# A change to a kernel

A Trainium2 kernel in raw Bass. Each change is traced through the code before it is run; then its result is given, and at the end why.

## The inputs

The reference program's inputs, by name, type and shape:

~~~text
x: float32 [8, 100, 512]
ctx_2048: float32 [8, 361, 512]
mask_BxSxS2_ff0: float32 [8, 100, 361]
L0_xattn_decay: float32 []
L0_xattn_W_in: float32 [512, 512]
L0_xattn_b_in: float32 [512]
L0_xattn_W_out: float32 [512, 512]
L0_xattn_b_out: float32 [512]
L0_xattn_gamma: float32 [512]
L0_xattn_beta: float32 [512]
L0_ffn_w1: float32 [2048, 512]
L0_ffn_w2: float32 [512, 2048]
L0_ffn_gamma: float32 [512]
L1_xattn_wq: float32 [512, 512]
L1_xattn_bq: float32 [512]
L1_xattn_wk: float32 [512, 512]
L1_xattn_bk: float32 [512]
L1_xattn_wv: float32 [512, 512]
L1_xattn_bv: float32 [512]
L1_xattn_wo: float32 [512, 512]
L1_xattn_bo: float32 [512]
L1_ffn_gate_w: float32 [8, 512]
L1_ffn_gate_b: float32 [8]
L1_ffn_bias: float32 [8]
L1_ffn_w1: float32 [8, 352, 512]
L1_ffn_b1: float32 [8, 352]
L1_ffn_w2: float32 [8, 512, 352]
L1_ffn_b2: float32 [8, 512]
~~~

## The kernel

This version passes the check below. Parts that the changes do not touch are left out, as marked.

~~~python
from contextlib import ExitStack
import concourse.bass as bass
from concourse import mybir
ALU = mybir.AluOpType
ACT = mybir.ActivationFunctionType
AX = mybir.AxisListType
F32 = mybir.dt.float32
F32R = mybir.dt.float32r
BF16 = mybir.dt.bfloat16
FP8 = mybir.dt.float8e4
I32 = mybir.dt.int32
B, S, D = 8, 100, 512
T = 361
P = 128
KC = D // P
NT = 3
TC = -(-T // NT)
TP = 364
HEADS, HD = 16, 32
HPC = P // HD
VW = HEADS * HD
FF = 2048
FC = FF // P
NW = 4
WP = D * FF // P // NW
E, EH = 8, 352
EC = P
EHP = 3 * EC
TOPK = 2
NBLK = (B * S * TOPK + E * (P - 1)) // P
ZW = D + E + 8
C_TOK = D + E
LN_EPS, RMS_EPS = 1e-5, 1e-6
MAGIC = 1.5 * 2.0 ** 23
QMAX = 127.0
def block_kernel(nc, x, ctxT, mask, decay, win, b_in, wout, b_out, gamma0, beta0, w1, w2, gammaf,
                 wq, bq, wk, bk, wv, bv, wo, bo, gate_w, gate_b, gate_bias, ew1, eb1, ew2, out):
    with ExitStack() as whole:
        def sb(stack, name, shape, dt=F32):
            return stack.enter_context(nc.sbuf_tensor(name, shape, dt))
        sems = {}
        def sem(name):
            if name not in sems:
                sems[name] = whole.enter_context(nc.semaphore(name))
            return sems[name]
# ... lines 46 to 49 left out
        def after(count):
            return count + 1
        summ_dram = nc.dram_tensor("summary_rows", [B, D], F32, kind="Internal").ap()
        slots_in = nc.dram_tensor("slots_in", [NBLK * P, ZW], F32, kind="Internal").ap()
        sums_out = nc.dram_tensor("sums_out", [B * S + P, D], F32, kind="Internal").ap()
        swo_dram = nc.dram_tensor("wo_scales", [D], F32, kind="Internal").ap()
        CT = sb(whole, "CT", [P, B, KC * TP])
        VS = sb(whole, "VS", [P, B * NT * VW])
        XR = sb(whole, "XR", [P, B, D])
        ident = sb(whole, "ident", [P, P])
        identb = sb(whole, "identb", [P, P], BF16)
        ones = sb(whole, "ones", [P, P])
        before = sb(whole, "before", [P, P])
        zeros = sb(whole, "zeros", [P, ZW // 2])
        cols = sb(whole, "cols", [P, 48])
        ps = whole.enter_context(nc.psum_tensor("ps", [P, 8, 512], F32))
        def vs(b):
            return VS[:, bass.ds(b * (NT * VW), NT * VW)]
        a = ExitStack()
        wkH, wkL = sb(a, "wkH", [P, KC, D], F32R), sb(a, "wkL", [P, KC, D], F32R)
# ... lines 70 to 97 left out
        def stage(i):
            at = 2 * NT * VW + (i % NW) * WP
            return VS[:, at:at + WP]
        bb = ExitStack()
        staging = ExitStack()
        wst = sb(staging, "wst", [P, 2, KC, D])
        wstb = sb(staging, "wstb", [P, 2, KC, D], BF16)
        qn = sb(bb, "qn", [P, 2, KC, S])
        maskS = sb(bb, "maskS", [P, 2, T + 1])
        sN = sb(bb, "sN", [P, HPC, TP])
        pE = sb(bb, "pE", [P, HPC, NT * TC + 1])
        pT = sb(bb, "pT", [P, 2 * KC, NT, S])
        sums, oTs = sb(bb, "sums", [P, 2, HEADS]), sb(bb, "oTs", [P, KC, S])
        nmx = sb(bb, "nmx", [P, HEADS])
        oN = sb(bb, "oN", [P, D])
        oQb = sb(bb, "oQb", [P, D], BF16)
        oQT = sb(bb, "oQT", [P, KC, S], BF16)
        g2 = sb(bb, "g2", [P, D])
        xq2b = sb(bb, "xq2b", [P, D], BF16)
        xq2T = sb(bb, "xq2T", [P, KC, S], BF16)
        xbo = sb(bb, "xbo", [P, D])
        y2 = sb(bb, "y2", [P, D])
        sxB = sb(bb, "sxB", [P, S])
        t1 = sb(bb, "qt", [P, KC, S])
        swqB, bqB = sb(bb, "swqB", [P, KC, S]), sb(bb, "bqB", [P, KC, S])
        bvB, boB, swoB = sb(bb, "bvB", [P, D]), sb(bb, "boB", [P, D]), sb(bb, "swoB", [P, D])
        wqT = sb(bb, "wqT", [P, 2, KC, D], BF16)
        wsm = sb(bb, "wsm", [P, 4, 2, KC])
        bqS = sb(bb, "bqS", [P, KC])
        st6b, mvb = sb(bb, "st6b", [P, 6]), sb(bb, "mvb", [P, 2])
        tb = sb(bb, "tb", [P, 24])
        rinv = sb(bb, "rinv", [P, HEADS])
        bb.close()
        staging.close()
        cc = ExitStack()
        z, zT = sb(cc, "z", [P, B, ZW]), sb(cc, "zT", [P, 2, KC, S])
        st6c, mvc = sb(cc, "st6c", [P, B, 6]), sb(cc, "mvc", [P, B, 2])
        rsc = sb(cc, "rsc", [P, 2, B])
        gwT, gbB = sb(cc, "gwT", [P, KC, E]), sb(cc, "gbB", [P, 2, E])
        sc, sc2, cand = (sb(cc, n_, [P, B, E]) for n_ in ("sc", "sc2", "cand"))
        hot = sb(cc, "hot", [P, 3, B, E])
        best = sb(cc, "best", [P, 2, B])
        first_ = sb(cc, "first", [P, 2, B])
        iot = sb(cc, "iot", [P, B, E])
        gate = sb(cc, "gate", [P, 4, B])
# ... lines 143 to 154 left out
        C_MAGIC, C_NMAGIC, C_HALF, C_DEC, C_K, C_SUM = 0, 1, 2, 3, 4, 5
        C_EXP = 6
        def batches(eng, body):
            body(0, 0, 0, True, False)
            with eng.Fori(0, B // 2 - 1) as it:
                body(it * 2 + 1, 1, it, False, False)
                body(it * 2 + 2, 0, it + 1, False, False)
            body(B - 1, 1, B // 2 - 1, False, True)
        def passes(eng, body):
            with eng.Fori(0, B - 1) as b:
                body(b, False)
            body(B - 1, True)
        def blocks(body):
            for s in range(NBLK + 1):
                body(s, s % 2, s // 2)
        def started(s):
            return s > 0
        def within(s, ahead):
            return s + ahead < NBLK
        def block_expert(engine, s):
            return nc.values_load(blk_x[0:1, bass.ds(s, 1)], engines=[engine], min_val=0, max_val=E - 1,
                                  skip_runtime_bounds_check_because="it is a count held to E - 1 when made")
        def chain(eng, name, per):
            class Chain:
                def turn(self, t):
                    self.base, self.k = t * per, 0
                def __call__(self, ins, by_itself=False):
                    self.k += 1
                    ins.then_inc(sem(name), 1)
                    if by_itself:
                        alone(eng, (name, self.base + self.k))
                    else:
                        eng.wait_ge(sem(name), self.base + self.k)
                def end(self):
                    assert self.k == per, (name, self.k)
            return Chain()
        TURN = 2
        def groups_mixed(groups):
            return groups + 2
        def behind(b, i, first):
            if i >= 0:
                return b, i
            return None if first else (b - 1, i + HEADS)
        def read_by_heads(eng, b):
            for r in range(HPC):
                eng.wait_ge(sem(f"score{r}"), after((b + 1) * KC))
        def alone(eng, *waits):
            for name, v in waits:
                eng.wait_ge(sem(name), v)
            eng.sem_inc(sem("gone_on"), 1)
        block = whole.enter_context(nc.Block())
        @block.sync
        def _(sp):
# ... lines 208 to 230 left out
            for i in range(NBLK // 4):
                sp.dma_start(slots_in[i * 4 * P:(i + 1) * 4 * P].rearrange("(p r) (q c) -> p (r q) c", r=4, q=2),
                             zeros[:].unsqueeze(1).to_broadcast([P, 8, ZW // 2])).then_inc(sem("slots_zero"), 16)
            sp.wait_ge(sem("summ_ready"), 1)
            sp.dma_start(summ_dram, summ).then_inc(sem("scratch_out"), 16)
# ... lines 236 to 252 left out
            def expert_loads(b, j, more):
                if more:
                    sp.wait_ge(sem("mask_used"), b + 1)
                    sp.dma_start(maskS[0:S, j, 0:T], mask[b + 2]).then_inc(sem(f"mask_in{j}"), 16)
                read_by_heads(sp, b)
                sp.dma_start(CT[:, b, 0:KC * EH], ew1[b]).then_inc(sem("experts_in"), 16)
                sp.wait_ge(sem("mixed"), groups_mixed((b + 1) * KC))
                sp.dma_start(vs(b)[0:EC, 0:3 * D], ew2[b]).then_inc(sem("experts_in"), 16)
            with sp.Fori(0, B // 2 - 1) as it:
# ... lines 262 to 272 left out
            def load_block(s):
                sp.dma_start(xin[:, s % 2], slots_in[s * P:(s + 1) * P]).then_inc(sem(f"x_in{s % 2}"), 16)
# ... lines 275 to 284 left out
        def _(g):
            n = [0]
            def step(ins):
                n[0] += 1
                ins.then_inc(sem("pool_setup"), 1)
                g.wait_ge(sem("pool_setup"), n[0])
# ... lines 291 to 300 left out
            def rsqrt(dst, src, tmp, eps, tag, count, width=1):
                g.tensor_scalar(tmp, src, eps, None, ALU.add).then_inc(sem(tag + "_t"), 1)
                g.wait_ge(sem(tag + "_t"), count)
                half = cols[0:S, C_HALF:C_HALF + 1]
                half = half if width == 1 else half.to_broadcast([S, width])
                return g.tensor_tensor(dst, tmp, half, ALU.pow)
            g.wait_ge(sem("mv_all"), B)
            rsqrt(rs0[0:S, :], mv0[0:S, :, 1], rs0[0:S, :], LN_EPS, "rs_all", 1, B).then_inc(sem("rs_all"), 1)
            def norms(b):
# ... lines 310 to 321 left out
                g.tensor_tensor(tk[0:S, 7:8], tk[0:S, 3:4], tk[0:S, 6:7], ALU.mult).then_inc(sem("uscale"), 1)
            def body(b, last):
                alone(g, ("h_round", b + 1), ("t2", after(b * 2)))
                g.tensor_scalar(hq[0:S, FF // 2:], h[0:S, FF // 2:], -MAGIC, 1.0, ALU.add, ALU.mult)\
                 .then_inc(sem("hq1"), 1)
                if not last:
                    norms(b + 1)
            g.wait_ge(sem("vec_in"), 64)
# ... lines 330 to 333 left out
            g.wait_ge(sem("a_done"), 4)
            for i in range(HPC):
                g.memset(pE[0:S, i, T:NT * TC + 1], 0.0).then_inc(sem("pool_setup"), 1)
            def rstd_b(b):
                alone(g, ("mvB", b + 1))
                rsqrt(tb[0:S, 1:2], mvb[0:S, 1:2], tb[0:S, 0:1], LN_EPS, "rsB_t", b + 1).then_inc(sem("rsB"), 1)
            def norm_x(b):
                alone(g, ("rsB", b + 1), ("xq2b", b))
                g.tensor_scalar(g2[0:S], XR[0:S, b, :], mvb[0:S, 0:1], tb[0:S, 1:2], ALU.subtract, ALU.mult)\
                 .then_inc(sem("normed"), 1)
            def scale_q(b, j):
                g.wait_ge(sem("q_taken"), b + 1)
                g.tensor_tensor(t1[:], t1[:], swqB[:], ALU.mult).then_inc(sem("q_scaled"), 1)
                g.wait_ge(sem("q_scaled"), b + 1)
                g.tensor_tensor(qn[:, j], t1[:], bqB[:], ALU.add).then_inc(sem("q_ready"), 1)
            def with_bo(b):
                g.wait_ge(sem("x3"), after(b))
                g.tensor_tensor(xbo[0:S], XR[0:S, b, :], boB[0:S], ALU.add).then_inc(sem("xbo"), 1)
            def add_bv(b):
                g.wait_ge(sem("o_norm"), after(b + 1))
                g.tensor_tensor(oN[0:S], oN[0:S], bvB[0:S], ALU.add).then_inc(sem("o_biased"), 1)
            def x_out(b):
                g.wait_ge(sem("y2"), b + 1)
                g.wait_ge(sem("xbo"), b + 1)
                g.tensor_tensor(XR[0:S, b, :], y2[0:S], xbo[0:S], ALU.add).then_inc(sem("x3"), 1)
            def body(b, j, u, first, last):
                if not last:
                    rstd_b(b + 1)
                    norm_x(b + 1)
                if not first:
                    with_bo(b - 1)
                    add_bv(b - 1)
                if not last:
                    scale_q(b + 1, 1 - j)
                if not first:
                    x_out(b - 1)
            rstd_b(0)
            norm_x(0)
            scale_q(0, 0)
            g.wait_ge(sem("bvo_in"), 48)
            for b in range(B):
                body(b, b % 2, b // 2, b == 0, b == B - 1)
            with_bo(B - 1)
            add_bv(B - 1)
            x_out(B - 1)
            g.wait_ge(sem("x3"), after(B))
            g.tensor_copy(cols[:, 20:21], cols[:, 1:2]).then_inc(sem("b_done"), 1)
            g.wait_ge(sem("b_done"), 4)
            g.iota(iot[:], [[0, B], [1, E]], base=0, channel_multiplier=0, allow_small_or_imprecise_dtypes=True)\
             .then_inc(sem("c_setup"), 1)
            g.iota(blk_no[:], [[1, NBLK], [0, E]], base=0, channel_multiplier=0, allow_small_or_imprecise_dtypes=True)\
             .then_inc(sem("c_setup"), 1)
            for j in range(2):
                g.memset(hs[:, j, EH:EH + 1], 1.0).then_inc(sem("c_setup"), 1)
                g.memset(hs[:, j, EH + 1:EHP], 0.0).then_inc(sem("c_setup"), 1)
            g.iota(z[0:S, :, C_TOK:ZW], [[S, B], [0, ZW - C_TOK]], base=1, channel_multiplier=1,
# ... lines 390 to 410 left out
        def _(act):
            act.wait_ge(sem("biases_in"), 48)
            act.activation(cols[:, C_EXP:C_EXP + 1], cols[:, C_DEC:C_DEC + 1], ACT.Exp, scale=-1.0)\
               .then_inc(sem("decay_exp"), 1)
            act.wait_ge(sem("stage_in0"), 16)
            act.copy(wkH[:].rearrange("p k n -> p (k n)"), stage(0)).then_inc(sem("wkvH"), 1)
            act.wait_ge(sem("stage_in1"), 16)
            act.copy(wvH[:].rearrange("p k n -> p (k n)"), stage(1)).then_inc(sem("wkvH"), 1)
            act.wait_ge(sem("consts"), 1)
            def high_context(b):
                act.copy(cxH[:].rearrange("p k t -> p (k t)"), CT[:, b, :]).then_inc(sem("cxH"), 1)
            for w in range(2):
                for c in range(NW):
                    slot = (2 + c) % NW
                    act.wait_ge(sem(f"stage_in{slot}"), 16 * (w + 1 + (slot < 2)))
                    if w + c:
                        act.wait_ge(sem("abs_sum"), NW * w + c)
                    act.activation(hq[:, 0:WP], stage(slot), ACT.Abs, accum_out=asum[:, w, c:c + 1])\
                       .then_inc(sem("abs_sum"), 1)
                if w == 1:
# ... lines 431 to 434 left out
                for c in range(NW):
                    act.activation(stage(2 + c), stage(2 + c), ACT.Identity, bias=cols[:, C_MAGIC:C_MAGIC + 1],
                                   scale=wsc[:, w, 2:3]).then_inc(sem("w_round"), 1)
            def body(b, last):
                for m in range(KC):
                    if m == KC - 1:
                        act.wait_ge(sem("t1"), after(b + 1))
                        act.copy(xqT[:].rearrange("p k s -> p (k s)"), ps[:, 6, 0:KC * S // 2].bitcast(BF16))\
                           .then_inc(sem("xqT"), 1)
                    alone(act, ("k_mm", b * KC + m + 1))
                    act.activation(CT[:, b, m * TP:(m + 1) * TP], ps[:, m % 2, 0:TP], ACT.Identity,
                                   bias=biases[:, 1, m:m + 1]).then_inc(sem("k_copied"), 1)
                act.wait_ge(sem("dq1"), b + 1)
                act.wait_ge(sem("hq0"), after(b))
                act.wait_ge(sem("hq1"), after(b))
                for m in range(4):
                    act.wait_ge(sem("g1"), after(b * 4 + m + 1))
                    act.activation(h[0:S, m * 512:(m + 1) * 512], ps[0:S, 2 + m, :], ACT.Gelu,
                                   scale=tk[0:S, 12:13]).then_inc(sem("gelu"), 1)
                for half in range(2):
                    act.wait_ge(sem("t2"), after(b * 2 + 1 + half))
                    act.copy(hqT[:, half * 8:half * 8 + 8, :].rearrange("p k s -> p (k s)"),
                             ps[:, 6 + half, 0:4 * S].bitcast(BF16)).then_inc(sem("hqT0"), 1)
                if not last:
                    alone(act, ("v_mm", after((b + 1) * NT)))
                    high_context(b + 1)
            passes(act, body)
            act.wait_ge(sem("hqT0"), after(2 * B))
            act.copy(cols[:, 21:22], cols[:, 0:1]).then_inc(sem("a_done"), 1)
            act.wait_ge(sem("a_done"), 4)
            act.wait_ge(sem("wscale"), 2)
            for w in range(2):
                for j in range(KC):
                    act.activation(wst[:, w, j, :], wst[:, w, j, :], ACT.Identity, bias=cols[:, C_MAGIC:C_MAGIC + 1],
                                   scale=wsm[:, 2, w, j:j + 1]).then_inc(sem("wq_round"), 1)
            for i in range(0, 8, 2):
                act.wait_ge(sem("wq_t"), i + 1)
                act.copy(wqT[:, i // KC, i % KC, :], ps[:, i, 0:D // 2].bitcast(BF16)).then_inc(sem("wqT_act"), 1)
            def turned_x(b):
                act.wait_ge(sem("xq2_t"), b + 1)
                act.copy(xq2T[:].rearrange("p k s -> p (k s)"), ps[:, 7, 0:KC * S // 2].bitcast(BF16))\
                   .then_inc(sem("xq2T"), 1)
            def turned_o(b):
                act.wait_ge(sem("oq_t"), b + 1)
                act.copy(oQT[:].rearrange("p k s -> p (k s)"), ps[:, 7, 0:KC * S // 2].bitcast(BF16))\
                   .then_inc(sem("oQT"), 1)
            def copy_turned(bt, ht):
                r, n = ht % 2, bt * 8 + ht // 2
                act.wait_ge(sem(f"p_turned{r}"), after(n + 1))
                act.wait_ge(sem("mixed"), groups_mixed(bt * KC + ht // HPC - 1))
                act.copy(pT[0:TC, ht % (2 * HPC)].rearrange("p c s -> p (c s)"), ps[0:TC, 4 + r, 0:NT * S])\
                   .then_inc(sem(f"p_copied{r}"), 1)
            def body(b, j, u, first, last):
                for h_ in range(HEADS):
                    g, q = h_ // HPC, h_ % HPC
                    act.wait_ge(sem(f"masked{q}"), after(b * KC + g + 1))
                    if not (first and g == 0):
                        act.wait_ge(sem(f"p_turned{h_ % 2}"), after(b * 8 + h_ // 2 - 1))
                    act.activation(pE[0:S, q, 0:T], sN[0:S, q, 0:T], ACT.Exp, scale=-1.0, bias=nmx[0:S, h_:h_ + 1],
                                   accum_out=sums[0:S, j, h_:h_ + 1]).then_inc(sem(f"exp{q}"), 1)
                    at_turn = behind(b, h_ - TURN, first)
                    if at_turn:
                        copy_turned(*at_turn)
                    if h_ == 6 and not last:
                        turned_x(b + 1)
                    if h_ == 2 and not first:
                        rows_out(b - 1)
                    if h_ == 11 and not first:
                        turned_o(b - 1)
            def rows_out(b):
                act.wait_ge(sem("mixed"), groups_mixed((b + 1) * KC))
                act.wait_ge(sem("o_back"), after(b))
                act.copy(oTs[:].rearrange("p k s -> p (k s)"), ps[:, 6, 0:KC * S]).then_inc(sem("oT_out"), 1)
            act.wait_ge(sem("wq_t"), 8)
            turned_x(0)
            batches(act, body)
            for ht in range(HEADS - TURN, HEADS):
                copy_turned(B - 1, ht)
            rows_out(B - 1)
            turned_o(B - 1)
            act.wait_ge(sem("oQT"), after(B))
            act.copy(cols[:, 21:22], cols[:, 1:2]).then_inc(sem("b_done"), 1)
            act.wait_ge(sem("b_done"), 4)
            for b in range(B):
                act.wait_ge(sem("z_t"), b + 1)
                act.copy(zT[:, b % 2].rearrange("p k s -> p (k s)"), ps[:, b % 2, 0:KC * S]).then_inc(sem("zT"), 1)
            act.wait_ge(sem("gap"), 1)
            act.activation(gate[0:S, 1], gate[0:S, 0], ACT.Exp).then_inc(sem("gap_exp"), 1)
            def step(s, j, u):
                if started(s):
                    act.wait_ge(sem("h_turned"), s)
                    act.copy(hTe[0:EC, 1 - j].rearrange("p c s -> p (c s)"), ps[0:EC, 5 - j, 0:3 * P])\
                       .then_inc(sem("hT"), 1)
                if within(s, 0):
                    act.wait_ge(sem("h_biased"), s + 1)
                    act.activation(hs[:, j, 0:EH], hb[:, j], ACT.Silu).then_inc(sem("h_act"), 1)
                if started(s):
                    act.wait_ge(sem("y_mm"), s)
                    if s > 2:
                        act.wait_ge(sem(f"y_out{1 - j}"), 16 * ((s - 1) // 2))
                    act.wait_ge(sem("x_taken"), s)
                    act.activation(yb[:, 1 - j], ps[:, 7 - j, :], ACT.Copy, scale=share[:, s - 1:s])\
                       .then_inc(sem("y_copied"), 1)
            act.wait_ge(sem("c_setup"), 8)
            blocks(step)
        @block.tensor
        def _(pe):
            for name in credited:
                pe.sem_inc(sem(name), 1)
            pe.sem_inc(sem("mixed"), 2)
            pe.wait_ge(sem("consts"), 1)
            def weight_total(w):
                pe.wait_ge(sem("abs_sum"), NW * (w + 1))
                pe.matmul(ps[:, 5, w * NW:(w + 1) * NW], ones[:, :], asum[:, w, :], start=True, stop=True)\
                  .then_inc(sem("pe_once"), 1)
            pe.wait_ge(sem("kvw"), KC * B)
# ... lines 551 to 564 left out
            def keys(b, m):
                if m < 2:
                    pe.wait_ge(sem("v_copied"), after(b * NT))
                else:
                    pe.wait_ge(sem("k_copied"), after(b * KC + m - 1))
# ... lines 570 to 576 left out
            def values(b, c):
                if c < 2:
                    pe.wait_ge(sem("k_copied"), after(b * KC + c + 3))
                else:
                    pe.wait_ge(sem("v_copied"), after(b * NT + 1))
                n = 0
                for cx, wt in ((cxH, wvH), (cxH, wvL), (cxL, wvH)):
                    for k in range(KC):
                        mm = pe.matmul(ps[0:TC, c % 2, :], cx[:, k, c * TC:(c + 1) * TC], wt[:, k, :],
                                       start=(n == 0), stop=(n == 3 * KC - 1))
                        n += 1
                mm.then_inc(sem("v_mm"), 1)
            def body(b, last):
                pe.wait_ge(sem("cxL"), b + 1)
                for m in range(KC - 1):
                    keys(b, m)
                pe.wait_ge(sem("xqb"), b + 1)
                pe.wait_ge(sem("hqT0"), after(b * 2))
                for k in range(KC):
                    mm = pe.transpose(ps[:, 6, k * S // 2:(k + 1) * S // 2].bitcast(BF16), xqb[0:S, k * P:(k + 1) * P],
                                      identb[0:S, 0:S])
                mm.then_inc(sem("t1"), 1)
                keys(b, KC - 1)
                alone(pe, ("xqT", b + 1), ("ternary", NW), ("gelu", after(b * 4)))
                for m in range(4):
                    for k in range(KC):
                        mm = pe.matmul(ps[0:S, 2 + m, :], xqT[:, k, :], w1q[:, k * FF + m * 512:k * FF + (m + 1) * 512],
                                       start=(k == 0), stop=(k == KC - 1))
                    mm.then_inc(sem("g1"), 1)
                values(b, 0)
                values(b, 1)
                pe.wait_ge(sem("hq0"), after(b + 1))
                pe.wait_ge(sem("hq1"), after(b + 1))
                pe.wait_ge(sem("x2"), after(b))
                for half in range(2):
                    for k in range(8):
                        mm = pe.transpose(ps[:, 6 + half, k * S // 2:(k + 1) * S // 2].bitcast(BF16),
                                          hq[0:S, (half * 8 + k) * P:(half * 8 + k + 1) * P], identb[0:S, 0:S])
                    mm.then_inc(sem("t2"), 1)
                values(b, 2)
                alone(pe, ("hqT0", after(b * 2 + 2)), ("ternary", 2 * NW))
                for k in range(FC):
                    mm = pe.matmul(ps[0:S, 7, :], hqT[:, k, :], w2q[:, k * D:(k + 1) * D],
                                   start=(k == 0), stop=(k == FC - 1))
                mm.then_inc(sem("g2"), 1)
            passes(pe, body)
            pe.wait_ge(sem("x2"), after(B))
            pe.matmul(ps[:, 0, 0:1], ones[:, :], ones[:, 0:1], start=True, stop=True).then_inc(sem("a_done"), 1)
            pe.wait_ge(sem("a_done"), 4)
            for i in range(8):
# ... lines 627 to 634 left out
            def turn_rows(src, name, b):
                for k in range(KC):
                    mm = pe.transpose(ps[:, 7, k * S // 2:(k + 1) * S // 2].bitcast(BF16), src[0:S, k * P:(k + 1) * P],
                                      identb[0:S, 0:S])
                mm.then_inc(sem(name), 1)
            def queries(b):
                pe.wait_ge(sem("xq2T"), b + 1)
                pe.transpose(ps[:, 7, KC * S:(KC + 1) * S], tb[0:S, 4:5].to_broadcast([S, P]), ident[0:S, 0:S])
                for m in range(KC):
                    for k in range(KC):
                        mm = pe.matmul(ps[:, 7, m * S:(m + 1) * S], wqT[:, 0, k, m * P:(m + 1) * P], xq2T[:, k, :],
                                       start=(k == 0), stop=(k == KC - 1))
                mm.then_inc(sem("q_mm"), 1)
            def out_rows(b):
                pe.wait_ge(sem("oQT"), after(b + 1))
                for k in range(KC):
                    mm = pe.matmul(ps[0:S, 7, :], oQT[:, k, :], wqT[:, 1, k, :], start=(k == 0), stop=(k == KC - 1))
                mm.then_inc(sem("wo_mm"), 1)
            def scores(b, g):
                if g == 0:
                    pe.wait_ge(sem("q_ready"), b + 1)
                for r in range(HPC):
                    pe.wait_ge(sem(f"masked{r}"), after(b * KC + g))
                for r in range(HPC):
                    at = slice(r * HD, (r + 1) * HD)
                    pe.matmul(ps[0:S, r, 0:T], qn[at, b % 2, g, :], CT[at, b, g * TP:g * TP + T], start=True, stop=True)\
                      .then_inc(sem(f"score{r}"), 1)
            def turn_head(b, h_):
                r, n = h_ % 2, b * 8 + h_ // 2
                pe.wait_ge(sem(f"exp{h_ % HPC}"), after(b * KC + h_ // HPC + 1))
                pe.wait_ge(sem(f"p_copied{r}"), after(n))
                for c in range(NT):
                    mm = pe.transpose(ps[0:TC, 4 + r, c * S:(c + 1) * S], pE[0:S, h_ % HPC, c * TC:(c + 1) * TC],
                                      ident[0:S, 0:S])
                mm.then_inc(sem(f"p_turned{r}"), 1)
            def mix_group(b, g):
                for r in range(2):
                    pe.wait_ge(sem(f"p_copied{r}"), after(b * 8 + 2 * g + 2))
                if g == 0:
                    pe.wait_ge(sem("oT_out"), after(b))
                for c in range(NT):
                    for r in range(HPC):
                        at = c * VW + (g * HPC + r) * HD
                        mm = pe.matmul(ps[r * HD:(r + 1) * HD, 6, g * S:(g + 1) * S], vs(b)[0:TC, at:at + HD],
                                       pT[0:TC, (g * HPC + r) % (2 * HPC), c, :], start=(c == 0), stop=(c == NT - 1))
                mm.then_inc(sem("mixed"), 1)
            def rows_back(b):
                pe.wait_ge(sem("oT_out"), after(b + 1))
                pe.wait_ge(sem("x3"), after(b))
                for k in range(KC):
                    mm = pe.transpose(ps[0:S, 7, k * P:(k + 1) * P], oTs[:, k, :], ident[:, :])
                mm.then_inc(sem("o_back"), 1)
            def body(b):
                for h_ in range(HEADS):
                    g = h_ // HPC
                    if h_ % HPC == 0:
                        if g < KC - 1:
                            scores(b, g + 1)
                        elif b < B - 1:
                            scores(b + 1, 0)
                    turn_head(b, h_)
                    if h_ % HPC == 1 and b * KC + g:
                        mix_group(*divmod(b * KC + g - 1, KC))
                    if h_ == 2 and b:
                        rows_back(b - 1)
                    if h_ == 5 and b < B - 1:
                        pe.wait_ge(sem("xq2b"), b + 2)
                        pe.wait_ge(sem("o_norm"), after(b))
                        turn_rows(xq2b, "xq2_t", b + 1)
                    if h_ == 7 and b < B - 1:
                        queries(b + 1)
                    if h_ == 10 and b:
                        pe.wait_ge(sem("oQb"), after(b))
                        if b < B - 1:
                            pe.wait_ge(sem("q_taken"), b + 2)
                        turn_rows(oQb, "oq_t", b - 1)
                    if h_ == 11 and b:
                        out_rows(b - 1)
            pe.wait_ge(sem("xq2b"), 1)
# ... lines 714 to 723 left out
            pe.wait_ge(sem("x3"), after(B))
            pe.matmul(ps[:, 0, 0:1], ones[:, :], ones[:, 0:1], start=True, stop=True).then_inc(sem("b_done"), 1)
            pe.wait_ge(sem("b_done"), 4)
            pe.wait_ge(sem("experts_in"), 32 * E)
            pe.wait_ge(sem("c_in"), 64)
            for b in range(B + 1):
                if b < B:
                    pe.wait_ge(sem("z"), b + 1)
                    for k in range(KC):
                        mm = pe.transpose(ps[:, b % 2, k * S:(k + 1) * S], z[0:S, b, k * P:(k + 1) * P],
                                          ident[0:S, 0:S])
                    mm.then_inc(sem("z_t"), 1)
                if b:
# ... lines 737 to 744 left out
            for d in range(1, B):
                pe.matmul(ps[0:S, 3, d * E:B * E], ones[0:S, 0:S], both[:, 0:(B - d) * E],
                          start=False, stop=(d == B - 1))
            for b in range(B):
                mm = pe.matmul(ps[:, 4, 0:E], ones[0:S, :], both[:, b * E:(b + 1) * E], start=(b == 0), stop=(b == B - 1))
            mm.then_inc(sem("counts"), 1)
            def turn_x(s, j, u):
                pe.wait_ge(sem(f"x_in{j}"), u * 16 + 16)
                for k in range(KC):
                    mm = pe.transpose(ps[:, j, k * P:(k + 1) * P], xin[:, j, k * P:(k + 1) * P], ident[:, :])
                mm.then_inc(sem("x_turned"), 1)
            def step(s, j, u):
                if within(s, 0):
                    e = block_expert(mybir.EngineType.PE, s)
                    pe.wait_ge(sem("xT"), s + 1)
                    for k in range(KC):
                        mm = pe.matmul(ps[:, 2 + j, 0:EH], xT[:, j, k, :], CT[:, e, k * EH:(k + 1) * EH],
                                       start=(k == 0), stop=(k == KC - 1))
                    mm.then_inc(sem("h_mm"), 1)
                if started(s):
                    pe.wait_ge(sem("h_act"), s)
                    for c in range(3):
                        mm = pe.transpose(ps[0:EC, 5 - j, c * P:(c + 1) * P], hs[:, 1 - j, c * EC:(c + 1) * EC], ident[:, :])
                    mm.then_inc(sem("h_turned"), 1)
                if within(s, 1):
                    turn_x(s + 1, 1 - j, u + j)
                if started(s):
                    e = block_expert(mybir.EngineType.PE, s - 1)
                    pe.wait_ge(sem("hT"), s)
                    for c in range(3):
                        mm = pe.matmul(ps[:, 7 - j, :], hTe[0:EC, 1 - j, c, :], vs(e)[0:EC, c * D:(c + 1) * D],
                                       start=(c == 0), stop=(c == 2))
                    mm.then_inc(sem("y_mm"), 1)
# ... lines 778 to 781 left out
        def _(dve):
# ... lines 783 to 800 left out
            for b in range(B):
                dve.wait_ge(sem(f"ctx_in{b}"), 16)
                for k in range(KC):
# ... lines 804 to 806 left out
                    dve.tensor_tensor_reduce(out=junk[i % 3], in0=CT[:, b, k * TP:k * TP + T], in1=cw[:, 0:T],
                                             scale=1.0, scalar=0.0, op0=ALU.mult, op1=ALU.add,
                                             accum_out=kvw[:, k, b:b + 1]).then_inc(sem("kvw"), 1)
            def w_scale(w):
                dve.wait_ge(sem("pe_once"), 2 * w + 2)
                ch(dve.tensor_reduce(wsc[:, w, 0:1], ps[:, 5, w * NW:(w + 1) * NW], AX.X, ALU.add))
                ch(dve.tensor_scalar(wsc[:, w, 1:2], wsc[:, w, 0:1], 1.0 / (D * FF), 1e-5, ALU.mult, ALU.max))
                dve.reciprocal(wsc[:, w, 2:3], wsc[:, w, 1:2]).then_inc(sem("w_scale"), 1)
            def ternary(w):
                dst = (w1q, w2q)[w]
                for c in range(NW):
                    dve.wait_ge(sem("w_round"), NW * w + c + 1)
                    ch(dve.tensor_scalar(stage(2 + c), stage(2 + c), MAGIC - 1.0, MAGIC + 1.0, ALU.max, ALU.min))
                    dve.tensor_scalar(dst[:, c * WP:(c + 1) * WP], stage(2 + c), MAGIC, None, ALU.subtract,
                                      saturate=False).then_inc(sem("ternary"), 1)
            dve.wait_ge(sem("pe_once"), 1)
            dve.tensor_tensor(xm[:], ps[:, 7, 0:KC * B].rearrange("p (k b) -> p k b", k=KC),
                              biases[:, 2, :].unsqueeze(2).to_broadcast([P, KC, B]), ALU.add).then_inc(sem("xm"), 1)
            w_scale(0)
            ternary(0)
# ... lines 827 to 833 left out
            def low_context(b):
                dve.wait_ge(sem("cxH"), b + 1)
                dve.tensor_tensor(cxL[:].rearrange("p k t -> p (k t)"), CT[:, b, :],
                                  cxH[:].rearrange("p k t -> p (k t)").bitcast(F32), ALU.subtract)\
                   .then_inc(sem("cxL"), 1)
# ... lines 839 to 860 left out
            def ffn_rows(b):
# ... lines 862 to 878 left out
                chr_.end()
            def body(b, last):
                ch.turn(b)
                xr = XR[0:S, b, :]
                dve.wait_ge(sem("gelu"), after(b * 4))
                dve.tensor_scalar(tk[0:S, 12:13], tk[0:S, 9:10], wsc[0:S, 0, 1:2], 1.0 / QMAX, ALU.mult, ALU.mult)\
                   .then_inc(sem("dq1"), 1)
                for m in range(4):
                    dve.wait_ge(sem("gelu"), after(b * 4 + m + 1))
                    ins = dve.tensor_reduce(tk[0:S, 14 + m:15 + m], h[0:S, m * 512:(m + 1) * 512], AX.X, ALU.max,
                                            apply_absolute_value=True)
                ch(ins)
                ch(dve.tensor_reduce(tk[0:S, 18:19], tk[0:S, 14:18], AX.X, ALU.max))
                ch(dve.tensor_scalar(tk[0:S, 19:20], tk[0:S, 18:19], 1e-5, None, ALU.max))
                ch(dve.reciprocal(tk[0:S, 20:21], tk[0:S, 19:20]))
                ch(dve.tensor_scalar(tk[0:S, 21:22], tk[0:S, 20:21], QMAX, None, ALU.mult))
                dve.tensor_scalar(h[0:S, FF // 2:], h[0:S, FF // 2:], tk[0:S, 21:22], MAGIC, ALU.mult, ALU.add)\
                   .then_inc(sem("h_round"), 1)
                ch(dve.tensor_scalar(h[0:S, 0:FF // 2], h[0:S, 0:FF // 2], tk[0:S, 21:22], MAGIC, ALU.mult, ALU.add))
                dve.wait_ge(sem("t2"), after(b * 2))
                dve.tensor_scalar(hq[0:S, 0:FF // 2], h[0:S, 0:FF // 2], MAGIC, None, ALU.subtract)\
                   .then_inc(sem("hq0"), 1)
                for c in range(NT):
                    if c == NT - 1 and not last:
                        rows(b + 1)
                    dve.wait_ge(sem("v_mm"), after(b * NT + c + 1))
                    dve.tensor_copy(vs(b)[0:TC, c * VW:(c + 1) * VW], ps[0:TC, c % 2, :]).then_inc(sem("v_copied"), 1)
                if not last:
                    low_context(b + 1)
                ch(dve.tensor_scalar(tk[0:S, 22:23], tk[0:S, 19:20], wsc[0:S, 1, 1:2], 1.0 / QMAX, ALU.mult, ALU.mult))
                if not last:
                    ffn_rows(b + 1)
                dve.wait_ge(sem("g2"), after(b + 1))
                dve.scalar_tensor_tensor(out=xr, in0=ps[0:S, 7, :], scalar=tk[0:S, 22:23], in1=xr,
                                         op0=ALU.mult, op1=ALU.add).then_inc(sem("x2"), 1)
                ch.end()
            rows(0)
            ffn_rows(0)
# ... lines 917 to 928 left out
            dve.wait_ge(sem("wscale"), 1)
            dve.reciprocal(wsm[:, 2], wsm[:, 1]).then_inc(sem("wscale"), 1)
            dve.wait_ge(sem("wqo_in"), 48)
            inv = float(HD) ** -0.5
            for m in range(KC):
                dve.tensor_scalar(swqB[:, m, :], ones[:, 0:S], wsm[:, 1, 0, m:m + 1], inv, ALU.mult, ALU.mult)
                ch(dve.tensor_scalar(bqB[:, m, :], ones[:, 0:S], bqS[:, m:m + 1], inv, ALU.mult, ALU.mult))
            for i in range(8):
                dve.wait_ge(sem("wq_round"), i + 1)
                dve.tensor_scalar(wstb[:, i // KC, i % KC, :], wst[:, i // KC, i % KC, :], MAGIC, None, ALU.subtract)\
                   .then_inc(sem("wq_b"), 1)
            for i in range(1, 8, 2):
                dve.wait_ge(sem("wq_t"), i + 1)
                dve.tensor_copy(wqT[:, i // KC, i % KC, :], ps[:, i, 0:D // 2].bitcast(BF16)).then_inc(sem("wqT_dve"), 1)
            dve.wait_ge(sem("bvo_in"), 48)
            chp, chf = chain(dve, "dve_prep", 6), chain(dve, "dve_finish", 5)
            def row_scale(ch, rows, am, scale, inv_):
                ch(dve.tensor_reduce(am, rows, AX.X, ALU.max, apply_absolute_value=True))
                ch(dve.tensor_scalar(scale, am, 1.0 / QMAX, 1e-8, ALU.mult, ALU.max))
                ch(dve.reciprocal(inv_, scale))
            def prep_stats(b, j):
                chp.turn(b)
                chp(dve.bn_stats(st6b[0:S], XR[0:S, b, :]), True)
                dve.bn_aggr(mvb[0:S], st6b[0:S]).then_inc(sem("mvB"), 1)
            def prep_scale(b, j):
                dve.wait_ge(sem("normed"), b + 1)
                row_scale(chp, g2[0:S], tb[0:S, 3:4], tb[0:S, 4:5], tb[0:S, 5:6])
            def prep_round(b, j):
                chp(dve.tensor_scalar(g2[0:S], g2[0:S], tb[0:S, 5:6], MAGIC, ALU.mult, ALU.add))
                dve.tensor_scalar(xq2b[0:S], g2[0:S], MAGIC, None, ALU.subtract).then_inc(sem("xq2b"), 1)
            def prep_rescale(b, j):
                dve.wait_ge(sem("q_mm"), b + 1)
                chp(dve.tensor_copy(sxB[:], ps[:, 7, KC * S:(KC + 1) * S]))
                dve.tensor_tensor(t1[:], ps[:, 7, 0:KC * S].rearrange("p (k s) -> p k s", k=KC),
                                  sxB[:].unsqueeze(1).to_broadcast([P, KC, S]), ALU.mult).then_inc(sem("q_taken"), 1)
            def finish1(b, j):
                chf.turn(b)
                dve.wait_ge(sem("o_back"), after(b + 1))
                chf(dve.reciprocal(rinv[0:S], sums[0:S, j]))
                dve.tensor_tensor(oN[0:S].rearrange("p (h w) -> p h w", h=HEADS),
                                  ps[0:S, 7, :].rearrange("p (h w) -> p h w", h=HEADS),
                                  rinv[0:S].unsqueeze(2).to_broadcast([S, HEADS, HD]), ALU.mult).then_inc(sem("o_norm"), 1)
            def finish3(b, j):
                dve.wait_ge(sem("o_biased"), b + 1)
                row_scale(chf, oN[0:S], tb[0:S, 6:7], tb[0:S, 7:8], tb[0:S, 8:9])
            def finish4(b, j):
                chf(dve.tensor_scalar(oN[0:S], oN[0:S], tb[0:S, 8:9], MAGIC, ALU.mult, ALU.add))
                dve.tensor_scalar(oQb[0:S], oN[0:S], MAGIC, None, ALU.subtract).then_inc(sem("oQb"), 1)
            def finish5(b, j):
                dve.wait_ge(sem("wo_mm"), b + 1)
                dve.wait_ge(sem("x3"), after(b))
                (dve.scalar_tensor_tensor(out=y2[0:S], in0=ps[0:S, 7, :], scalar=tb[0:S, 7:8], in1=swoB[0:S],
                                          op0=ALU.mult, op1=ALU.mult).then_inc(sem("y2"), 1))
                chf.end()
            def body(b, j, u, first, last):
                dve.wait_ge(sem(f"mask_in{j}"), 16 * u + 16)
                for h_ in range(HEADS):
                    q, n = h_ % HPC, b * KC + h_ // HPC
                    alone(dve, (f"score{q}", after(n + 1)), (f"exp{q}", after(n)))
                    dve.tensor_tensor_reduce(out=sN[0:S, q, 0:T], in0=ps[0:S, q, 0:T], in1=maskS[0:S, j, 0:T],
                                             scale=-1.0, scalar=3.4e38, op0=ALU.add, op1=ALU.min,
                                             accum_out=nmx[0:S, h_:h_ + 1]).then_inc(sem(f"masked{q}"), 1)
                    if not first and h_ in finish_at:
                        finish_at[h_](b - 1, 1 - j)
                    if not last and h_ in prep_at:
                        prep_at[h_](b + 1, 1 - j)
                dve.tensor_copy(cols[:, 24:25], cols[:, 0:1]).then_inc(sem("mask_used"), 1)
            finish_at = {7: finish1, 9: finish3, 10: finish4, 15: finish5}
            prep_at = {0: prep_stats, 4: prep_scale, 5: prep_round, 12: prep_rescale}
            for step in prep_at.values():
                step(0, 0)
            batches(dve, body)
            for step in finish_at.values():
                step(B - 1, (B - 1) % 2)
            dve.wait_ge(sem("x3"), after(B))
            dve.tensor_copy(cols[:, 22:23], cols[:, 1:2]).then_inc(sem("b_done"), 1)
            dve.wait_ge(sem("b_done"), 4)
            dve.wait_ge(sem("c_in"), 64)
            dve.wait_ge(sem("c_setup"), 8)
            ch = once
            for b in range(B):
                ch(dve.bn_stats(st6c[0:S, b, :], XR[0:S, b, :]))
                dve.bn_aggr(mvc[0:S, b, :], st6c[0:S, b, :]).then_inc(sem("mv_all"), 1)
            dve.wait_ge(sem("rs_all"), 2)
            for b in range(B):
# ... lines 1014 to 1016 left out
            def over_b(v):
                return v.unsqueeze(1).to_broadcast([S, B, E])
            def over_e(v):
                return v.unsqueeze(2).to_broadcast([S, B, E])
            ch(dve.tensor_tensor(sc2[0:S], ps[0:S, 2, 0:B * E].rearrange("p (b e) -> p b e", b=B),
                                 over_b(gbB[0:S, 0]), ALU.add))
# ... lines 1023 to 1037 left out
            ch(dve.tensor_scalar(gate[0:S, 0], gate[0:S, 1], 1.0, None, ALU.add))
            ch(dve.reciprocal(gate[0:S, 2], gate[0:S, 0]))
            ch(dve.tensor_tensor(gate[0:S, 3], gate[0:S, 1], gate[0:S, 2], ALU.mult))
            ch(dve.tensor_tensor(cand[0:S], hot[0:S, 0], over_e(gate[0:S, 2]), ALU.mult))
# ... lines 1042 to 1047 left out
            ch(dve.tensor_scalar(need[:, 2], need[:, 1], MAGIC, None, ALU.subtract))
            ch(dve.tensor_tensor_scan(out=need[:, 3], data0=ones[:, 0:E], data1=need[:, 2], initial=0.0,
                                      op0=ALU.mult, op1=ALU.add))
            ch(dve.tensor_tensor(need[:, 4], need[:, 3], need[:, 2], ALU.subtract))
# ... lines 1052 to 1063 left out
            def copy_x(s, j):
                dve.wait_ge(sem("x_turned"), s + 1)
                dve.tensor_copy(xT[:, j].rearrange("p k s -> p (k s)"), ps[:, j, :]).then_inc(sem("xT"), 1)
            def take_x(s, j, e):
                dve.tensor_copy(share[:, s:s + 1], xin[:, j, bass.ds(D + e, 1)])
                ch(dve.tensor_scalar(vacant[:, s:s + 1], xin[:, j, C_TOK:C_TOK + 1], 0.0, part[:], ALU.is_equal, ALU.mult))
                dve.tensor_scalar(backI[:, s:s + 1], xin[:, j, C_TOK:C_TOK + 1], vacant[:, s:s + 1], -1.0, ALU.add, ALU.add)\
                   .then_inc(sem("x_taken"), 1)
            def step(s, j, u):
                if within(s, 0):
                    e = block_expert(mybir.EngineType.DVE, s)
                    take_x(s, j, e)
                    alone(dve, ("h_mm", s + 1))
                    dve.tensor_tensor(hb[:, j], ps[:, 2 + j, 0:EH], b1B[:, e, :], ALU.add).then_inc(sem("h_biased"), 1)
                if within(s, 1):
                    copy_x(s + 1, 1 - j)
            copy_x(0, 0)
            blocks(step)
def kernel(**inputs):
# ... lines 1083 to 1086 left out
    def chunked(w):
        return w.reshape(-1, P, w.shape[-1]).transpose(1, 0, 2)
    def column(v):
        return v.reshape(-1, P).T
    def pieces(w):
        return w.reshape(P, NW, -1).transpose(1, 0, 2)
# ... lines 1093 to 1126 left out
    for name, v in laid:
        arrays[f"in_{name}"] = np.ascontiguousarray(v)
        args.append(nc.dram_tensor(f"in_{name}", v.shape, F32, kind="ExternalInput").ap())
    args.append(nc.dram_tensor("out_0", (B, S, D), F32, kind="ExternalOutput").ap())
# ... lines 1131 to 1134 left out
~~~

## The check

Each version is built for the chip and then run in the instruction-level simulator with its race detector on. The run must end, and the outputs must be finite and agree with the reference within bounds. A version can fail by a data race, a semaphore race, a deadlock, NaN or inf, wrong values, a read of memory that it has not written, or a refusal by the build. The simulator fills memory that was never written with NaN and refuses most reads of bytes that still belong to an earlier tile.

## Change 1, to the kernel above

~~~diff
--- before.py
+++ after.py
@@ -107,7 +107,7 @@
         sN = sb(bb, "sN", [P, HPC, TP])
         pE = sb(bb, "pE", [P, HPC, NT * TC + 1])
         pT = sb(bb, "pT", [P, 2 * KC, NT, S])
-        sums, oTs = sb(bb, "sums", [P, 2, HEADS]), sb(bb, "oTs", [P, KC, S])
+        rinvT, oTs = sb(bb, "rinvT", [P, S]), sb(bb, "oTs", [P, 2, KC, S])
         nmx = sb(bb, "nmx", [P, HEADS])
         oN = sb(bb, "oN", [P, D])
         oQb = sb(bb, "oQb", [P, D], BF16)
@@ -126,7 +126,6 @@
         bqS = sb(bb, "bqS", [P, KC])
         st6b, mvb = sb(bb, "st6b", [P, 6]), sb(bb, "mvb", [P, 2])
         tb = sb(bb, "tb", [P, 24])
-        rinv = sb(bb, "rinv", [P, HEADS])
         bb.close()
         staging.close()
         cc = ExitStack()
@@ -349,9 +348,6 @@
             def with_bo(b):
                 g.wait_ge(sem("x3"), after(b))
                 g.tensor_tensor(xbo[0:S], XR[0:S, b, :], boB[0:S], ALU.add).then_inc(sem("xbo"), 1)
-            def add_bv(b):
-                g.wait_ge(sem("o_norm"), after(b + 1))
-                g.tensor_tensor(oN[0:S], oN[0:S], bvB[0:S], ALU.add).then_inc(sem("o_biased"), 1)
             def x_out(b):
                 g.wait_ge(sem("y2"), b + 1)
                 g.wait_ge(sem("xbo"), b + 1)
@@ -362,7 +358,6 @@
                     norm_x(b + 1)
                 if not first:
                     with_bo(b - 1)
-                    add_bv(b - 1)
                 if not last:
                     scale_q(b + 1, 1 - j)
                 if not first:
@@ -374,7 +369,6 @@
             for b in range(B):
                 body(b, b % 2, b // 2, b == 0, b == B - 1)
             with_bo(B - 1)
-            add_bv(B - 1)
             x_out(B - 1)
             g.wait_ge(sem("x3"), after(B))
             g.tensor_copy(cols[:, 20:21], cols[:, 1:2]).then_inc(sem("b_done"), 1)
@@ -490,27 +484,19 @@
                     act.wait_ge(sem(f"masked{q}"), after(b * KC + g + 1))
                     if not (first and g == 0):
                         act.wait_ge(sem(f"p_turned{h_ % 2}"), after(b * 8 + h_ // 2 - 1))
-                    act.activation(pE[0:S, q, 0:T], sN[0:S, q, 0:T], ACT.Exp, scale=-1.0, bias=nmx[0:S, h_:h_ + 1],
-                                   accum_out=sums[0:S, j, h_:h_ + 1]).then_inc(sem(f"exp{q}"), 1)
+                    act.activation(pE[0:S, q, 0:T], sN[0:S, q, 0:T], ACT.Exp, scale=-1.0, bias=nmx[0:S, h_:h_ + 1]).then_inc(sem(f"exp{q}"), 1)
                     at_turn = behind(b, h_ - TURN, first)
                     if at_turn:
                         copy_turned(*at_turn)
-                    if h_ == 6 and not last:
+                    if h_ == 7 and not last:
                         turned_x(b + 1)
-                    if h_ == 2 and not first:
-                        rows_out(b - 1)
                     if h_ == 11 and not first:
                         turned_o(b - 1)
-            def rows_out(b):
-                act.wait_ge(sem("mixed"), groups_mixed((b + 1) * KC))
-                act.wait_ge(sem("o_back"), after(b))
-                act.copy(oTs[:].rearrange("p k s -> p (k s)"), ps[:, 6, 0:KC * S]).then_inc(sem("oT_out"), 1)
             act.wait_ge(sem("wq_t"), 8)
             turned_x(0)
             batches(act, body)
             for ht in range(HEADS - TURN, HEADS):
                 copy_turned(B - 1, ht)
-            rows_out(B - 1)
             turned_o(B - 1)
             act.wait_ge(sem("oQT"), after(B))
             act.copy(cols[:, 21:22], cols[:, 1:2]).then_inc(sem("b_done"), 1)
@@ -670,8 +656,11 @@
             def mix_group(b, g):
                 for r in range(2):
                     pe.wait_ge(sem(f"p_copied{r}"), after(b * 8 + 2 * g + 2))
-                if g == 0:
-                    pe.wait_ge(sem("oT_out"), after(b))
+                pe.wait_ge(sem("oT_out"), after(b * KC + g))
+                for c in range(NT):
+                    for r in range(HPC):
+                        pe.matmul(ps[r * HD:(r + 1) * HD, 6, KC * S:(KC + 1) * S], ones[0:TC, 0:HD],
+                                  pT[0:TC, (g * HPC + r) % (2 * HPC), c, :], start=(c == 0), stop=(c == NT - 1))
                 for c in range(NT):
                     for r in range(HPC):
                         at = c * VW + (g * HPC + r) * HD
@@ -679,10 +668,10 @@
                                        pT[0:TC, (g * HPC + r) % (2 * HPC), c, :], start=(c == 0), stop=(c == NT - 1))
                 mm.then_inc(sem("mixed"), 1)
             def rows_back(b):
-                pe.wait_ge(sem("oT_out"), after(b + 1))
+                pe.wait_ge(sem("oT_out"), after((b + 1) * KC))
                 pe.wait_ge(sem("x3"), after(b))
                 for k in range(KC):
-                    mm = pe.transpose(ps[0:S, 7, k * P:(k + 1) * P], oTs[:, k, :], ident[:, :])
+                    mm = pe.transpose(ps[0:S, 7, k * P:(k + 1) * P], oTs[:, b % 2, k, :], ident[:, :])
                 mm.then_inc(sem("o_back"), 1)
             def body(b):
                 for h_ in range(HEADS):
@@ -695,9 +684,9 @@
                     turn_head(b, h_)
                     if h_ % HPC == 1 and b * KC + g:
                         mix_group(*divmod(b * KC + g - 1, KC))
-                    if h_ == 2 and b:
+                    if h_ == 3 and b:
                         rows_back(b - 1)
-                    if h_ == 5 and b < B - 1:
+                    if h_ == 6 and b < B - 1:
                         pe.wait_ge(sem("xq2b"), b + 2)
                         pe.wait_ge(sem("o_norm"), after(b))
                         turn_rows(xq2b, "xq2_t", b + 1)
@@ -941,7 +930,7 @@
                 dve.wait_ge(sem("wq_t"), i + 1)
                 dve.tensor_copy(wqT[:, i // KC, i % KC, :], ps[:, i, 0:D // 2].bitcast(BF16)).then_inc(sem("wqT_dve"), 1)
             dve.wait_ge(sem("bvo_in"), 48)
-            chp, chf = chain(dve, "dve_prep", 6), chain(dve, "dve_finish", 5)
+            chp, chf = chain(dve, "dve_prep", 6), chain(dve, "dve_finish", 4)
             def row_scale(ch, rows, am, scale, inv_):
                 ch(dve.tensor_reduce(am, rows, AX.X, ALU.max, apply_absolute_value=True))
                 ch(dve.tensor_scalar(scale, am, 1.0 / QMAX, 1e-8, ALU.mult, ALU.max))
@@ -961,15 +950,17 @@
                 chp(dve.tensor_copy(sxB[:], ps[:, 7, KC * S:(KC + 1) * S]))
                 dve.tensor_tensor(t1[:], ps[:, 7, 0:KC * S].rearrange("p (k s) -> p k s", k=KC),
                                   sxB[:].unsqueeze(1).to_broadcast([P, KC, S]), ALU.mult).then_inc(sem("q_taken"), 1)
+            def divide(b, j, g):
+                dve.wait_ge(sem("mixed"), groups_mixed(b * KC + g + 1))
+                dve.reciprocal(rinvT[:], ps[:, 6, KC * S:(KC + 1) * S]).then_inc(sem("sums_inverse"), 1)
+                dve.wait_ge(sem("sums_inverse"), b * KC + g + 1)
+                dve.tensor_tensor(oTs[:, j, g, :], ps[:, 6, g * S:(g + 1) * S], rinvT[:], ALU.mult).then_inc(sem("oT_out"), 1)
             def finish1(b, j):
                 chf.turn(b)
                 dve.wait_ge(sem("o_back"), after(b + 1))
-                chf(dve.reciprocal(rinv[0:S], sums[0:S, j]))
-                dve.tensor_tensor(oN[0:S].rearrange("p (h w) -> p h w", h=HEADS),
-                                  ps[0:S, 7, :].rearrange("p (h w) -> p h w", h=HEADS),
-                                  rinv[0:S].unsqueeze(2).to_broadcast([S, HEADS, HD]), ALU.mult).then_inc(sem("o_norm"), 1)
+                dve.tensor_tensor(oN[0:S], ps[0:S, 7, :], bvB[0:S], ALU.add).then_inc(sem("o_norm"), 1)
             def finish3(b, j):
-                dve.wait_ge(sem("o_biased"), b + 1)
+                dve.wait_ge(sem("o_norm"), after(b + 1))
                 row_scale(chf, oN[0:S], tb[0:S, 6:7], tb[0:S, 7:8], tb[0:S, 8:9])
             def finish4(b, j):
                 chf(dve.tensor_scalar(oN[0:S], oN[0:S], tb[0:S, 8:9], MAGIC, ALU.mult, ALU.add))
@@ -988,16 +979,21 @@
                     dve.tensor_tensor_reduce(out=sN[0:S, q, 0:T], in0=ps[0:S, q, 0:T], in1=maskS[0:S, j, 0:T],
                                              scale=-1.0, scalar=3.4e38, op0=ALU.add, op1=ALU.min,
                                              accum_out=nmx[0:S, h_:h_ + 1]).then_inc(sem(f"masked{q}"), 1)
+                    at_divide = behind(b, h_ // HPC * HPC - 2 * HPC, first)
+                    if at_divide and h_ % HPC == 2:
+                        divide(at_divide[0], j if h_ >= 2 * HPC else 1 - j, at_divide[1] // HPC)
                     if not first and h_ in finish_at:
                         finish_at[h_](b - 1, 1 - j)
                     if not last and h_ in prep_at:
                         prep_at[h_](b + 1, 1 - j)
                 dve.tensor_copy(cols[:, 24:25], cols[:, 0:1]).then_inc(sem("mask_used"), 1)
-            finish_at = {7: finish1, 9: finish3, 10: finish4, 15: finish5}
+            finish_at = {8: finish1, 9: finish3, 10: finish4, 15: finish5}
             prep_at = {0: prep_stats, 4: prep_scale, 5: prep_round, 12: prep_rescale}
             for step in prep_at.values():
                 step(0, 0)
             batches(dve, body)
+            for g in range(KC - 2, KC):
+                divide(B - 1, (B - 1) % 2, g)
             for step in finish_at.values():
                 step(B - 1, (B - 1) % 2)
             dve.wait_ge(sem("x3"), after(B))
~~~

### Trace

**Step 1. Hunks in order.**
- `sums` goes. `rinvT` [P, S] is new. `oTs` becomes [P, 2, KC, S].
- `rinv` [P, HEADS] goes.
- Pool: `add_bv`, its two calls and semaphore `o_biased` go.
- ACT: the exp loses `accum_out`, `turned_x` moves from h_=6 to 7, and `rows_out` goes.
- PE `mix_group`: waits `oT_out` per group and adds 12 matmuls of `ones` into bank 6, columns 400:500.
- PE `rows_back`: waits `after((b + 1) * KC)` and reads `oTs[:, b % 2]`. It moves to h_=3, and `turn_rows(xq2b)` moves to h_=6.
- DVE: `dve_finish` is 4 per turn. `divide` is new with `sums_inverse`. `finish1` adds `bvB`, `finish3` waits `o_norm`, and `finish1` moves to h_=8. Two divides join the tail.

**Step 2. Space.** Whole-kernel tensors shown: CT 46592, VS 49152, XR 16384, small ones about 3040, so 115168 bytes. The bb phase with staging, new sizes included, is about 87232. The total of 202400 stays below about 208 KiB. Lines 46 to 49 are left out. Net growth is 1600 + 400 - 192 = 1808 bytes.

**Step 3. Are the new sums right?** TC=121. `ones[0:TC, 0:HD]` is 121x32 and `pT[0:TC, slot, c, :]` is 121x100, giving 32 partitions x 100 columns at partitions 32r. Each row holds head r's sum over 363 positions. Columns 361 to 363 of `pE` are zeroed by `g.memset(pE[0:S, i, T:NT * TC + 1], 0.0)`, and exp writes only 0:T. Partition r*32+w of `ps[:, 6, g*S:...]` is the same head, so the elementwise product with `rinvT` divides correctly. All 128 partitions are written before `reciprocal(rinvT[:])`. Columns 400:500 fit the bank's 512.

**Step 4. Do two groups in bank 6 spoil each other?** Per the Trainium skill's PSUM page, a start clears bits over bank x quadrant but leaves data. For each r, the sums run c=0,1,2 to the stop before the mixing group starts in that quadrant. No group is open in a quadrant when another starts there. Earlier columns keep their data.

**Step 5. Bank 6 between PE and DVE.** Let n = b*KC+g. Mix n waits `oT_out` >= n+1, which with the one credit means n divides complete. `oT_out` was already waited through `after`; the `credited` list itself is not visible. Divide n waits `mixed` >= n+3, with two credits: mixes 0..n complete. The `mixed` increment sits on the last matmul; matmuls complete in program order, so the ones-matmuls are done too. n=0: waits 1 and 3. n=14: 15 and 17. n=31: 32 and 34. Strict alternation holds, so there is no bank conflict. ACT's only mid-phase read of bank 6, `rows_out`, is gone.

**Step 6. DVE divide order.** In body b, h_=2 gives `behind(b, -8)` -> (b-1, 8), g=2; h_=6 gives g=3 of b-1; h_=10 gives (b, 0); h_=14 gives (b, 1). For b=0 the first two are None. The tail does (7,2) and (7,3). `sums_inverse` therefore counts 1..32 and each wait b*KC+g+1 matches its own increment, closing the read-after-write on `rinvT`. The next write of `rinvT` follows `mixed`, which followed `oT_out` of the previous product. Slot choice: h_>=8 uses j, otherwise 1-j, which agrees with `b % 2` in `rows_back`.

**Step 7. Is `oTs` overwritten early?** Divide (b,0) at h_=10 reuses the slot of b-2. `finish1(b-2)` in body b-1 waited `o_back` for b-2 on the same DVE. Closed. `rows_back(b)` waits 1+4(b+1), all four groups.

**Step 8. Does the tighter handshake deadlock?** A middle body b:
- PE h_=0 scores(b,1) needs DVE heads 0..3, including divide (b-1,2), which needs mix (b-1,2) from PE h_=13 of b-1. Met.
- PE h_=1 mix (b-1,3) needs ACT's copy of head 15 at ACT h_=1, and divide (b-1,2). Met.
- PE h_=3 `rows_back(b-1)` needs divide (b-1,3) at DVE h_=6, which needs scores(b,1), ACT's exp of head 2 and mix from PE h_=1. All earlier.
- PE h_=6 `turn_rows` needs `o_norm` from DVE h_=8. That head needs scores(b,2) (PE h_=4) and ACT exp h_=4; `finish1` needs PE h_=3. Met. ACT takes this at h_=7, after exp 7 and copy of head 5, which is what PE `turn_head(b,7)` needs before `queries`.
- PE h_=8 scores(b,3) needs DVE h_=11, past divide (b,0), which needs mix at PE h_=5. Met.
- PE h_=9 mix (b,1) needs divide (b,0). Met. PE h_=10 needs `q_taken` from DVE h_=12, which needs scores at PE h_=8 and ACT h_=8. Met.
- PE h_=12 needs `masked3` at DVE h_=15, past divide (b,1), from PE h_=9. `finish5` at the end of h_=14..15 needs `wo_mm` from PE h_=11. Met.
- Tail: mix (7,3) waits 32, provided by divide (7,2); divide (7,3) then frees `rows_back(7)`. The PE tail, lines 714 to 723, is left out; only its wait through the changed functions is judged.

A slip above: `finish5` runs only at h_=15, after the masked increment; the conclusion is the same.

**Step 9. Bank 7.** `rows_back` writes it at h_=3, DVE reads it in `finish1`, `o_norm` increments on that read, and PE h_=6 waits for `o_norm`. ACT's copy gives `xq2T` before `queries`. `rows_back(0)` in body 1 follows `queries(1)`, whose read is ordered by `q_taken` -> `q_ready` -> scores(1,0). Each user has a wait.

**Step 10. Removed parts.** The bias is now added by `ps[0:S, 7, :] + bvB`, with DVE's own `bvo_in` 48 wait printed before. `finish3` waits `o_norm` b+2, so `oN` has landed. The chain is 3 (`row_scale`) + 1 (`finish4`) = 4, which suits `chf.end()`. Pool's dropped `o_norm` wait guarded only `oN`; `scale_q` keeps `q_taken`, `x_out` keeps `y2` and `xbo`. ACT's `pT` writes keep their `mixed` wait. No printed reader of `sums`, `rinv` or `o_biased` remains.

**Step 11. Operand rules.** Reciprocal reads PSUM fp32; the product and the bias add have one PSUM tensor input each, as VectorE requires. The new matmuls are fp32 with K from partition 0. Semaphore names: one removed, one added.

**Step 12. Forecast.** No fault stands. The riskiest new access is DVE reading bank 6 between mix groups; `pe.wait_ge(sem("oT_out"), after(b * KC + g))` closes it, and Step 8 shows the handshake turns. The remaining doubt is in left-out lines. A pass is expected.

Verdict before the run: it passes the check (chance of passing: 88 in 100).

### Result

The version passed the check.

## Why change 1 passed

A near version failed with a data race:

~~~text
RaceCondition: Single-core race (core 0)
READ(rinvT) without proper synchronization with prior op WRITE(rinvT) which is DVE instruction #579, but this READ is only synchronized with DVE instructions through #573.
Prior Instruction I-6220 : DVE Reciprocal wait:S[mixed]>=R[DVE_tmp_6217] out=[dt.float32@rinvT_set:[[100, 128], [1, 100]]] in=[dt.float32@ps_set+3472:[[4096, 128], [1, 100]]]  update:S[dve_divide]++1
Current Instruction I-6222 : DVE TensorTensor wait:S[dve_divide]>=3 out=[dt.float32@oTs_set+200:[[800, 128], [1, 100]]] in=[dt.float32@ps_set+3272:[[4096, 128], [1, 100]], dt.float32@rinvT_set:[[100, 128], [1, 100]]] op=AluOpType.mult  update:S[oT_out]++1
~~~

From that version to this one:

~~~diff
--- before.py
+++ after.py
@@ -931,5 +931,4 @@
                 dve.tensor_copy(wqT[:, i // KC, i % KC, :], ps[:, i, 0:D // 2].bitcast(BF16)).then_inc(sem("wqT_dve"), 1)
             dve.wait_ge(sem("bvo_in"), 48)
-            chd = chain(dve, "dve_divide", KC)
             chp, chf = chain(dve, "dve_prep", 6), chain(dve, "dve_finish", 4)
             def row_scale(ch, rows, am, scale, inv_):
@@ -954,10 +953,7 @@
             def divide(b, j, g):
                 dve.wait_ge(sem("mixed"), groups_mixed(b * KC + g + 1))
-                if g == 0:
-                    chd.turn(b)
-                chd(dve.reciprocal(rinvT[:], ps[:, 6, KC * S:(KC + 1) * S]))
+                dve.reciprocal(rinvT[:], ps[:, 6, KC * S:(KC + 1) * S]).then_inc(sem("sums_inverse"), 1)
+                dve.wait_ge(sem("sums_inverse"), b * KC + g + 1)
                 dve.tensor_tensor(oTs[:, j, g, :], ps[:, 6, g * S:(g + 1) * S], rinvT[:], ALU.mult).then_inc(sem("oT_out"), 1)
-                if g == KC - 1:
-                    chd.end()
             def finish1(b, j):
                 chf.turn(b)
~~~

The easiest break was DVE reading `rinvT` before its reciprocal lands. `dve.wait_ge(sem("sums_inverse"), b * KC + g + 1)` prevents it: the target comes from the `b` passed in, so it follows the `Fori` variable.

The near version used `chd`, whose `base` is Python state set by `turn` only at g == 0. Groups 2 and 3 are divided one body later. `batches` emits the `Fori` body once, so its first half emitted them with `base` still 0 from batch 0, a constant target of 3 for g = 2. Batch 0 needs 3; batch 2, divided by the same instruction on the next trip, needs 2*4+3 = 11. The count already exceeds 3 there, so the wait holds nothing back.

The message fits: `wait:S[dve_divide]>=3` is a literal, `oTs_set+200` is slot 0, g = 2, and `ps_set+3272` is 6*512+200. It reports READ(rinvT) against the Reciprocal's write, with synchronization only through #573 although the write is #579. The trip is not named; likely the second.

The deciding rule is in the code (`Chain`, `Fori`) and the message. The VectorE page adds that the DRAIN does not make a same-engine read-after-write safe. `chp` and `chf` call `turn` in the body that uses them.

The trace in hindsight. Step 6 decided it: it matched each `sums_inverse` target to its own increment for counts 1 to 32, and ordered the next write of `rinvT` behind `mixed` and `oT_out`. It did not ask how a target is emitted inside `Fori`, which is where the near version failed.

Step 8 wrote "`finish5` at the end of h_=14..15"; `finish_at` has it at 15 only, and the step corrected that itself. The 202400 bytes, growth 1808, and the waits 1/3, 15/17 and 32/34 recount correctly.

Steps 2, 5 and 8 touched left-out lines (46 to 49, the `credited` list, PE lines 714 to 723). The pass settles these doubts for the build and simulator; a chip is not run.

To carry over. When a semaphore target comes from Python state set once per turn, check that every use inside a `Fori` body is emitted after that turn's setting in the same body; work carried into the next body otherwise keeps a stale constant target.
